# A change to a kernel

A Trainium2 kernel in raw Bass. Each change is traced through the code before it is run; then its result is given, and at the end why.

## The inputs

From the reference program:

~~~python
kernel_name = 'mk_gnn_resnorm_d2_gnn_r32_375d34'
~~~

The reference program's inputs, by name, type and shape:

~~~text
x: float32 [3125, 256]
src: int32 [53125]
dst: int32 [53125]
edge_weight: float32 [53125]
L0_gnn_W_self: float32 [3, 256, 256]
L0_gnn_W_neigh: float32 [3, 256, 256]
L0_gnn_bias: float32 [3, 256]
~~~

## The kernel

This version passes the check below. Parts that the changes do not touch are left out, as marked.

~~~python
from contextlib import ExitStack
import concourse.bass as bass
from concourse import mybir
ALU = mybir.AluOpType
ACT = mybir.ActivationFunctionType
# ... lines 6 to 11 stand in the diff
E = 53125
LAYERS = 3
NP = 125
NT = N // NP
G5 = 5
NG = N // G5
GT = NG // NT
WIN = 128
ROWS = E // NP
KT = D // 128
LO = 2048.0
CHUNKS = (7, 6, 6, 6)
CW = max(CHUNKS)
STARTS = [sum(CHUNKS[:c]) for c in range(len(CHUNKS))]
BANKS = (4, 3, 3, 3, 3, 3, 3, 3)
BANK_STARTS = [sum(BANKS[:u]) for u in range(len(BANKS))]
# ... lines 28 to 36 stand in the diff
EPS = 1e-5
MAGIC = 12582912.0
HI_MAX = 60000.0
SLOTS = 3
def before(v, period, slots):
    if v >= slots:
        return v - slots
    last = (period - 1) - ((period - 1 - v) % slots)
    return last - period
def after(engine, sem, count):
    if isinstance(count, int) and count <= 0:
        return
    engine.wait_ge(sem, count)
# ... lines 50 to 65 left out
def build(nc, x, pairs, dst, heads, ew, w_self, w_neigh, bias, bias_cols, out, feat_t, g_feat, g_matrix):
    with ExitStack() as ctx:
# ... lines 68 to 77 left out
        hot_mem = sb("hot", [128, 4 * NP * CW], F16)
        hot = hot_mem[:, :].rearrange("p (r s n) -> p r s n", r=2, s=2)
# ... lines 80 to 84 left out
        ident = sb("ident", [128, 128], F32)
# ... lines 86 to 89 left out
        rest_t = sb("rest", [128, 2 * D], F32)
        h_sb = sb("h", [NP, 2, D], F32)
        rest = rest_t[0:NP, :].rearrange("p (r f) -> p r f", r=2)
# ... lines 93 to 96 left out
        small = sb("small", [NP, 64], F32)
        general = sb("general", [1, 1], I32)
        ramp = early[:, 0:NP * CW].rearrange("p (v n) -> p v n", n=CW)
        key_src = early[:, NP * CW:NP * CW + NG]
        key_dst = early[:, NP * CW + NG:NP * CW + 2 * NG]
# ... lines 102 to 104 left out
        w1 = late[:, 0:KT * D].rearrange("p (k n) -> p k n", k=KT)
        bias_row = late[0:NP, KT * D:KT * D + D]
        ramp_d = late[:, 768:768 + D]
# ... lines 108 to 123 left out
        x_turned = area(11072, G5, KT * NP, counts_mem_wide[:, :].bitcast(F32))
        rest_all = area(12352, NT, D)
        lo_scale = tmp[:, 18752:18752 + D]
        work = hot_mem[:, :].bitcast(F32)
# ... lines 128 to 139 stand in the diff
        mix = ps("mix", [128, 512])
        built = [turn[1], mix]
        msg = [own[1], agg[0], own[0], agg[1]]
        rows_in, heads_in = sem("rows_in"), sem("heads_in")
        found_in, win_in, win_w_in = sem("found_in"), sem("win_in"), sem("win_w_in")
        bias_in, bias_row_in, wn_in, ws_in = sem("bias_in"), sem("bias_row_in"), sem("wn_in"), sem("ws_in")
        feat_loaded = [sem(f"feat_loaded{q}") for q in range(G5)]
        x_turned_stored = [sem(f"x_turned_stored{q}") for q in range(G5)]
# ... lines 148 to 154 left out
        hot_ok, summed, kept = sem("hot_ok"), sem("summed"), sem("kept")
        xt_kept, feat_read = sem("xt_kept"), sem("feat_read")
# ... lines 157 to 159 left out
        h_turned, ht_kept = sem("h_turned"), sem("ht_kept")
        late_ok, edges_ok, edges_turned, factor_ok, scattered, w1_ok = (
            sem("late_ok"), sem("edges_ok"), sem("edges_turned"), sem("factor_ok"), sem("scattered"), sem("w1_ok"))
        xb_ok, var_ok, root_ok, mixed, out_ok = (
            sem("xb_ok"), sem("var_ok"), sem("root_ok"), sem("mixed"), sem("out_ok"))
# ... lines 165 to 167 left out
        var2_ok, root2_ok, res_ok = sem("var2_ok"), sem("root2_ok"), sem("res_ok")
        x_tiles = x.rearrange("(r p b) f -> r p b f", r=G5, p=NP)
        out_tiles = out.rearrange("(r p b) f -> r p b f", r=G5, p=NP)
        self_w = w_self.rearrange("l (k p) n -> l p k n", p=128)
# ... lines 172 to 177 stand in the diff
            return feat_out[:, q, 0:KT * NP].rearrange("p (k n) -> p k n", k=KT)
        per_row = [len([b for b in range(G5) if b % SLOTS == q]) for q in range(SLOTS)]
        def nth(n, j, b):
            if b < 0:
# ... lines 182 to 218 left out
        @block.sync
        def _(sp):
            sp.dma_start(heads_i, heads.rearrange("(a r) -> a r", a=1).broadcast_to([NP, ROWS])
                         ).then_inc(heads_in, 16)
# ... lines 223 to 234 stand in the diff
                        for q in range(G5 if j == 0 else 0):
                            sp.wait_ge(x_turned_stored[q], 16 * G5)
                    elif n % 2 == 0:
                        for q in range(SLOTS):
                            sp.wait_ge(feat_stored[q], 16 * per_row[q] * (G5 * (layer - 1) + j + 1))
                    for b in range(G5):
                        q, slot = b % SLOTS, feat_in[:, b % SLOTS, :]
                        if n % 2 == 0:
                            q, slot = b, wide_slot(b)
                            if j > 0:
                                sp.wait_ge(feat_read, NT * n + G5 * (j - 1) + b + 1)
                            elif b < SLOTS:
                                sp.wait_ge(feat_read, NT * n + before(b, G5, SLOTS) + 1)
                            else:
                                out_q = (2, 0)[b - SLOTS]
                                sp.wait_ge(feat_stored[out_q], 16 * per_row[out_q] * G5 * layer)
                        elif j == 0 and b < SLOTS:
                            sp.wait_ge(feat_read, NT * n - G5 + b + 1)
                        else:
                            sp.wait_ge(feat_read, NT * n + G5 * j + before(b, G5, SLOTS) + 1)
                        sp.dma_start(slot[:, 0:KT * NP], feat_t[layer, G5 * j + b]).then_inc(feat_loaded[q], 16)
                        if n == 5:
                            if j == 0 and b < SLOTS:
                                sp.wait_ge(feat_read, NT * n)
                                sp.wait_ge(feat_stored[b], 16 * per_row[b] * G5 * (LAYERS - 1))
# ... lines 260 to 264 left out
            for layer in range(LAYERS):
                if layer:
                    load_features(layer, 2 * layer)
                    sp.wait_ge(feat_read, 2 * NT * layer)
                    sp.dma_start(ws[:, :, :], self_w[layer]).then_inc(ws_in, 16)
                load_features(layer, 2 * layer + 1)
                if layer + 1 < LAYERS:
                    sp.wait_ge(feat_read if layer else msg_ok, NT * (2 * layer + 1))
                    sp.dma_start(wn[:, :, :], neigh_w[layer + 1]).then_inc(wn_in, 16)
        @block.gpsimd
        def _(pool):
            nc.gpsimd.memset(ident[:, :], 0.0).then_inc(pool_step, 1)
# ... lines 277 to 300 left out
            def see_tile(layer, j, b):
                at = 2 * (NT * layer + G5 * j + b)
                pool.wait_ge(hi_ok, NT * layer + G5 * j + b + 1)
                pool.wait_ge(range_seen, at + 2)
                tile = messages[:, G5 * j + b, 0:D]
                nc.gpsimd.tensor_tensor(square[:, :], tile, tile, ALU.mult).then_inc(range_seen, 1)
                pool.wait_ge(range_seen, at + 3)
                nc.gpsimd.tensor_tensor(squares[:, :], squares[:, :], square[:, :], ALU.add).then_inc(range_seen, 1)
# ... lines 309 to 313 left out
            nc.gpsimd.memset(lo_scale, LO).then_inc(pool_step, 1)
            pool.wait_ge(pool_step, 2)
            def low(j):
                for b in range(G5):
                    pool.wait_ge(rest_ok, G5 * j + b + 1)
                    nc.gpsimd.tensor_tensor(messages[:, G5 * j + b, D:2 * D], rest_all[:, G5 * j + b, :], lo_scale,
                                            ALU.mult).then_inc(lo_ok, 1)
            rows(pool, low)
            see_range(0)
            pool.wait_ge(hot_ok, NC_ROW * G5)
# ... lines 324 to 327 left out
            pool.dma_start(bias_row, bias[LAYERS - 1:LAYERS, :].broadcast_to([NP, D])).then_inc(bias_row_in, 16)
            see_range(1)
            pool.wait_ge(bias_row_in, 16)
            def store_out(j, b):
                j, b = (j - 1, b + G5) if b < 0 else (j, b)
                pool.wait_ge(res_ok, G5 * j + b + 1)
                pool.dma_start(out_tiles[j, :, b, :], res_sb[:, b % 2, :]).then_inc(out_stored[b % 2], 16)
            def add_bias(j):
                for b in range(G5):
                    q = b % SLOTS
# ... lines 338 to 347 stand in the diff
            nc.gpsimd.memset(square[:, :], 0.0).then_inc(special_done, 1)
            def general_path():
                nc.gpsimd.iota(g_ramp, pattern=[[1, N]], base=0, channel_multiplier=0,
# ... lines 351 to 356 left out
                with pool.Fori(0, ROWS) as r:
# ... lines 358 to 377 left out
        def _(pe):
            pe.wait_ge(constants, 3)
            pe.wait_ge(wn_in, 16)
            def first_messages(j):
                def message(j, b):
                    j, b = (j - 1, b + G5) if b < 0 else (j, b)
                    pe.wait_ge(xt_kept, G5 * j + b + 1)
                    after(pe, rest_ok, G5 * j + before(b, G5, 4) + 1)
                    for k in range(KT):
                        ins = nc.tensor.matmul(msg[b % 4][0:NP, 0:D], halves(x_turned[:, b, :])[:, k, :],
                                               wn[:, k, :], start=(k == 0), stop=(k == KT - 1))
                    ins.then_inc(msg_ok, 1)
                for b in range(G5):
                    pe.wait_ge(feat_loaded[b], 16 * loaded(0, j, b))
                    after(pe, xt_kept, G5 * j + before(b, G5, 2) + 1)
                    for k in range(KT):
                        ins = nc.tensor.transpose(turn[b % 2][:, k * NP:(k + 1) * NP],
                                                  wide_slot(b)[0:NP, k * 128:(k + 1) * 128],
                                                  ident[0:NP, 0:NP])
                    ins.then_inc(feat_read, 1)
# ... lines 398 to 406 left out
            pe.wait_ge(xt_kept, NT)
            for bank, keys in ((own, vc), (turn, vd)):
                for t in range(5):
                    to = bank[t // 4][:, WIN * (t % 4):WIN * (t % 4) + NP]
                    ins = nc.tensor.transpose(to, keys[:, t, :], ident[0:NP, 0:NP])
            ins.then_inc(keys_turned, 1)
            pe.wait_ge(keys_kept, 4)
            def count(j, b, g):
                k = max(k for k in range(NB_TILE) if BANK_STARTS[k] <= g)
                u, at = b * NB_TILE + k, (g - BANK_STARTS[k]) * NP
                if g in STARTS:
                    pe.wait_ge(hot_ok, NC_ROW * j + b * len(CHUNKS) + STARTS.index(g) + 1)
# ... lines 419 to 423 left out
                ins = nc.tensor.matmul(built[u % 2][0:NP, at:at + NP], one[0], one[1],
                                       start=True, stop=True)
                if at == (BANKS[k] - 1) * NP:
                    ins.then_inc(summed, 1)
            for b in range(G5):
                for g in range(GT):
                    count(0, b, g)
            def turn_h(layer, j, b):
                t = NT * layer + G5 * j + b
                pe.wait_ge(h_ok, t + 1)
# ... lines 434 to 440 stand in the diff
                def mix_h(j, b):
                    t = G5 * j + b
                    pe.wait_ge(ht_kept, 2 * NT + t + 1)
                    after(pe, out_ok, t)
                    for k in range(KT):
                        ins = nc.tensor.matmul(mix[0:NP, 0:D], ut_sb[:, b % G5 % 2, k, :], w1[:, k, :],
                                               start=(k == 0), stop=(k == KT - 1))
                    ins.then_inc(mixed, 1)
                def turn_edges():
                    pe.wait_ge(edges_ok, 1)
                    for q, window in enumerate((win_w, win_s, win_j)):
                        ins = nc.tensor.transpose(turn[1][:, q * GW:(q + 1) * GW], window[0:GW, :],
                                                  ident[0:GW, 0:GW])
# ... lines 454 to 462 stand in the diff
                        tile = NT * layer + G5 * j + b
                        lagged = not (isinstance(j, int) and j == 0 and b == 0)
                        read, base = (own_read, 0) if layer == 2 else (h_ok, NT * layer)
                        after(pe, read, base + G5 * j + before(b, G5, 3) + 1)
                        if build:
                            pe.wait_ge(kept, NB_ROW * (j + 1))
                        g = 0
                        for q in range(NT):
                            if not lagged and q in (0, 4):
                                pe.wait_ge(lo_ok, NT * (layer + 1) - (3 if q == 0 else 0))
                            ins = nc.tensor.matmul(agg[b % 3][0:NP, :], counts[:, G5 * q + b, bass.ds(j * NP, NP)],
                                                   messages[:, q, :], start=(q == 0), stop=(q == NT - 1))
                            if q == NT - 1:
                                ins.then_inc(agg_ok, 1)
                            if q == 6:
                                pe.wait_ge(feat_loaded[b % SLOTS], 16 * loaded(n, j, b))
                                after(pe, read, base + G5 * j + before(b, G5, 2) + 1)
                                for k in range(KT):
# ... lines 481 to 497 stand in the diff
                if layer == 0:
                    row(0, build=True)
                    with pe.Fori(1, G5 - 1) as j:
                        row(j, build=True)
                    pe.wait_ge(kept, NB_ROW * G5)
                    row(G5 - 1)
                elif layer == 1:
                    row(0)
                    with pe.Fori(1, 3) as j:
                        row(j)
                    row(3, edges=True, scattering=True)
                    row(4, scattering=True)
# ... lines 510 to 520 stand in the diff
                def row(j):
                    first = isinstance(j, int) and j == 0
                    for b in range(G5):
                        if first and b == 0:
                            pe.wait_ge(h_ok, NT * layer - 1)
                        if first and b == 2:
                            turn_h(layer - 1, G5, -1)
                        pe.wait_ge(feat_loaded[b], 16 * loaded(n, j, b))
                        after(pe, rest_ok, NT * layer + G5 * j + before(b, G5, 4) + 1)
                        for k in range(KT):
                            ins = nc.tensor.matmul(msg[b % 4][0:NP, 0:D], halves(wide_slot(b))[:, k, :],
                                                   wn[:, k, :], start=(k == 0), stop=(k == KT - 1))
                        ins.then_inc(feat_read, 1)
                rows(pe, row)
            aggregate(0)
# ... lines 536 to 542 stand in the diff
                with pe.Fori(0, ROWS) as r:
                    pe.wait_ge(g_key_ok, r + 1)
                    nc.tensor.transpose(turn[0][0:NP, 0:NP], g_keys, ident[0:NP, 0:NP]).then_inc(g_keys_t, 1)
                pe.wait_ge(g_in, 32)
                banks = agg + own + turn + [mix]
                for layer in range(LAYERS):
                    with pe.Fori(0, ROWS) as r:
# ... lines 550 to 557 left out
                    with pe.Fori(0, NT) as t:
                        at = t + (NT * layer + 1)
                        pe.wait_ge(g_tile_in, at * 32)
                        pe.wait_ge(g_mean_ok, at)
                        for q, side in enumerate((g_h, g_mean)):
                            for k in range(KT):
                                ins = nc.tensor.transpose(agg[0][:, (2 * q + k) * NP:(2 * q + k + 1) * NP],
                                                          side[:, k * 128:(k + 1) * 128], ident[0:NP, 0:NP])
                        ins.then_inc(g_turned, 1)
                        pe.wait_ge(g_kept, at if layer < 2 else t * 2 + (2 * NT + 1))
                        for q in range(4):
                            ins = nc.tensor.matmul(own[0][0:NP, 0:D], g_t[:, q, :], (ws, wn)[q // 2][:, q % 2, :],
                                                   start=(q == 0), stop=(q == 3))
                        ins.then_inc(g_prod, 1)
                        if layer == 2:
                            pe.wait_ge(g_unit, t + 1)
                            for k in range(KT):
                                ins = nc.tensor.transpose(agg[0][:, k * NP:(k + 1) * NP],
                                                          g_mean[:, k * 128:(k + 1) * 128], ident[0:NP, 0:NP])
                            ins.then_inc(g_turned, 1)
                            pe.wait_ge(g_kept, t * 2 + (2 * NT + 2))
                            for k in range(KT):
                                ins = nc.tensor.matmul(own[1][0:NP, 0:D], g_t[:, k, :], w1[:, k, :],
                                                       start=(k == 0), stop=(k == 1))
                            ins.then_inc(g_prod, 1)
            if_general(pe, general_path)
        @block.scalar
        def _(act):
            act.dma_start(rows_a, dst[0:E].rearrange("(p n) -> p n", n=ROWS)).then_inc(rows_in, 16)
            act.dma_start(rows_b, dst[1:E + 1].rearrange("(p n) -> p n", n=ROWS)).then_inc(rows_in, 16)
            def hi_of(layer, j, b):
                nc.scalar.activation(messages[:, G5 * j + b, 0:D], msg[b % 4][0:NP, 0:D], ACT.Copy).then_inc(hi_ok, 1)
            def first_row(j):
# ... lines 591 to 594 left out
                for b in range(G5):
                    tile = G5 * j + b
                    act.wait_ge(feat_read, tile + 1)
                    after(act, x_turned_stored[b], 16 * j)
                    after(act, msg_ok, tile - G5 + 1)
                    nc.scalar.activation(x_turned[:, b, :], turn[b % 2][:, 0:KT * NP],
# ... lines 601 to 608 stand in the diff
                first_row(j)
            hi(G5, -1)
            act.wait_ge(keys_turned, 1)
            for bank, keys in ((own, key_src), (turn, key_dst)):
                nc.scalar.activation(keys[:, 0:4 * NP].rearrange("p (t g) -> p t g", t=4),
                                     bank[0][:, :].rearrange("p (t g) -> p t g", g=WIN)[:, :, 0:NP],
                                     ACT.Copy).then_inc(keys_kept, 1)
                nc.scalar.activation(keys[:, 4 * NP:NG], bank[1][:, 0:NP], ACT.Copy).then_inc(keys_kept, 1)
# ... lines 617 to 619 left out
            for b in range(G5):
                act.wait_ge(x_turned_stored[b], 16 * G5)
            def keep_counts(j, b, units):
                for u in units:
                    m = BANKS[u]
                    act.wait_ge(summed, NB_ROW * j + b * NB_TILE + u + 1)
                    nc.scalar.activation(counts[:, :, bass.ds(j * NP + b * GT + BANK_STARTS[u], m)],
                                         built[u % 2][0:NP, 0:m * NP].rearrange(
                                             "p (m k) -> p k m", m=m), ACT.Copy).then_inc(kept, 1)
            for b in range(G5):
                keep_counts(0, b, range(NB_TILE))
            def keep_h(layer, j, b):
                j, b = (j - 1, b + G5) if b < 0 else (j, b)
                q, t = b % SLOTS, NT * layer + G5 * j + b
                act.wait_ge(h_turned, t + 1)
                after(act, feat_stored[q], 16 * (nth(layer, j, b) - 1))
                for k in range(KT):
                    ins = nc.scalar.activation(out_slot(q)[:, k, :], turn[0][:, k * NP:(k + 1) * NP], ACT.Relu,
                                               bias=bias_t[:, layer, k:k + 1])
                ins.then_inc(ht_kept, 1)
                act.wait_ge(ht_kept, t + 1)
# ... lines 641 to 655 left out
            def keep_hi(layer):
                act.wait_ge(agg_ok, NT * layer)
                act.wait_ge(range_seen, 2 * NT * layer + 2)
                def row(j):
                    for b in range(G5):
                        act.wait_ge(feat_read, 2 * NT * layer + G5 * j + b + 1)
# ... lines 662 to 666 left out
            def keep_row(j):
                for b in range(G5):
                    if not (isinstance(j, int) and j == 0 and b == 0):
                        keep_h(1, j, b - 1)
            keep_row(0)
            with act.Fori(1, 3) as j:
                keep_row(j)
            act.wait_ge(edges_turned, 1)
            nc.scalar.activation(turned, turn[1][:, 0:3 * GW].rearrange("p (q g) -> p q g", q=3),
# ... lines 676 to 705 stand in the diff
                act.wait_ge(g_zeroed, 1)
                for half in range(2):
                    act.dma_start(g_matrix.rearrange("(p n) a -> p (n a)", n=1024)[:, half * 512:half * 512 + 512],
                                  g_zero[0:64, :]).then_inc(g_cleared, 16)
                act.wait_ge(g_cleared, 32)
                with act.Fori(0, ROWS) as r:
                    act.dma_start(g_pair, pairs[bass.ds(r * NP, NP), :]).then_inc(g_pair_in, 16)
                    act.dma_start(g_w, ew[bass.ds(r * NP, NP)].rearrange("(p a) -> p a", a=1)).then_inc(g_w_in, 16)
                    act.wait_ge(g_scat, r * 16 + 16)
                act.dma_start(w1, g_matrix.rearrange("(k p n) a -> p k (n a)", k=KT, p=128)).then_inc(g_in, 16)
                for layer in range(LAYERS):
                    with act.Fori(0, ROWS) as r:
                        act.dma_start(g_pair, pairs[bass.ds(r * NP, NP), :]).then_inc(g_pair_in, 16)
# ... lines 719 to 722 left out
                    to = out if layer == LAYERS - 1 else g_feat[layer]
                    with act.Fori(0, NT) as t:
                        act.dma_start(g_h, feat[bass.ds(t * NP, NP), :]).then_inc(g_tile_in, 16)
                        act.dma_start(g_x, x[bass.ds(t * NP, NP), :]).then_inc(g_tile_in, 16)
                        for q in range(2 if layer == 2 else 1):
                            act.wait_ge(g_turned, t + (NT * layer + 1) if layer < 2 else t * 2 + (2 * NT + 1 + q))
                            n = 4 if q == 0 else 2
                            nc.scalar.activation(g_t[:, 0:n, :],
                                                 agg[0][:, 0:n * NP].rearrange("p (q n) -> p q n", q=n),
                                                 ACT.Copy).then_inc(g_kept, 1)
# ... lines 733 to 737 left out
                        act.dma_start(to[bass.ds(t * NP, NP), :], g_st).then_inc(g_stored, 16)
# ... lines 739 to 742 left out
        def _(dve):
# ... lines 744 to 758 left out
            def first_rest(j, b):
                tile = G5 * j + b
                dve.wait_ge(hi_ok, tile + 1)
                v.tensor_tensor(rest_all[:, tile, :], msg[b % 4][0:NP, 0:D], messages[:, tile, 0:D],
                                ALU.subtract).then_inc(rest_ok, 1)
# ... lines 764 to 775 left out
            def split(layer, tile, b):
                dve.wait_ge(hi_ok, NT * layer + tile + 1)
                after(dve, lo_ok, NT * layer + tile - b + before(b, G5, 2) + 1)
                v.tensor_tensor(rest[:, b % 2, :], msg[b % 4][0:NP, 0:D], messages[:, tile, 0:D],
                                ALU.subtract).then_inc(rest_ok, 1)
                dve.wait_ge(rest_ok, NT * layer + tile + 1)
                v.tensor_scalar(messages[:, tile, D:2 * D], rest[:, b % 2, :], LO, None, ALU.mult).then_inc(lo_ok, 1)
# ... lines 783 to 810 left out
            step(v.scalar_tensor_tensor(out=vd, in0=vd, scalar=5.0, in1=jd, op0=ALU.mult, op1=ALU.add))
            step(v.scalar_tensor_tensor(out=vd, in0=vb, scalar=25.0, in1=vd, op0=ALU.mult, op1=ALU.add))
            step(v.scalar_tensor_tensor(out=vd, in0=vd, scalar=1.0, in1=va, op0=ALU.add, op1=ALU.mult))
            v.tensor_scalar(vd, vd, 1.0, None, ALU.subtract).then_inc(keys_ok, 1)
            step(v.scalar_tensor_tensor(out=slot_j, in0=jd, scalar=1.0, in1=va, op0=ALU.add, op1=ALU.mult))
            step(v.tensor_copy(win_s[:, :], f_src[:, 0, :]))
            step(v.tensor_scalar(win_j[:, :], slot_j[:, 0, :], 1.0, None, ALU.subtract))
            dve.wait_ge(keys_kept, 4)
# ... lines 819 to 839 stand in the diff
                                        op0=ALU.is_gt, op1=ALU.mult))
            step.done()
# ... lines 842 to 861 stand in the diff
            step.end_rows(2 * G5)
            dve.wait_ge(summed, NB_ROW * G5)
            dve.wait_ge(late_ok, 2)
            step(v.memset(win_k, 0.0))
            step(v.tensor_scalar(win_v, win_j[0:GW, :], 0.0, None, ALU.is_ge))
            step(v.scalar_tensor_tensor(out=win_v, in0=win_s[0:GW, :], scalar=float(D), in1=win_v,
                                        op0=ALU.is_lt, op1=ALU.mult))
            step(v.scalar_tensor_tensor(out=win_q, in0=win_s[0:GW, :], scalar=5.0, in1=win_j[0:GW, :],
                                        op0=ALU.mult, op1=ALU.add))
            step(v.scalar_tensor_tensor(out=win_k[:, 0:WIN], in0=win_q, scalar=1.0, in1=win_v,
                                        op0=ALU.add, op1=ALU.mult))
            step.done()
            split_rows(1)
            def last_use(i):
                mine = win_k[:, bass.ds(i, NL)].unsqueeze(2).broadcast_to([GW, NL, WIN])
                theirs = win_k[:, 0:WIN].unsqueeze(1).broadcast_to([GW, NL, WIN])
                step(v.tensor_tensor(same, mine, theirs, ALU.is_equal))
                step(v.tensor_tensor(same, same, slot_no.unsqueeze(1).broadcast_to([GW, NL, WIN]), ALU.mult))
# ... lines 880 to 887 stand in the diff
                    last_use((G5 * j + b) * NL)
                    make_h(1, j, b).then_inc(h_ok, 1)
            row1(0)
            with dve.Fori(1, 3) as j:
                row1(j)
            step.base += 3 * 5 * G5
            step.start, step.k = step.base, 0
            step(v.tensor_tensor(last[:, 0:WIN], last[:, 0:WIN], slot_no, ALU.is_equal))
            step(v.scalar_tensor_tensor(out=last[:, 0:WIN], in0=win_k[:, 0:WIN], scalar=0.5, in1=last[:, 0:WIN],
# ... lines 897 to 913 stand in the diff
                step(v.bn_stats(small[:, at:at + 6], value))
                v.memset(small[:, 60:61], 0.0)
                v.bn_aggr(small[:, at + 6:at + 8], small[:, at:at + 6]).then_inc(var, 1)
                dve.wait_ge(root, t + 1)
                step(v.reciprocal(small[:, at + 9:at + 10], small[:, at + 8:at + 9]))
            def nth2(j, b):
                return (3, 2)[b % 2] * j + b // 2 + 1
            def finish(j, b):
                j, b = (j - 1, b + G5) if b < 0 else (j, b)
                t = G5 * j + b
# ... lines 924 to 930 stand in the diff
            def row2(j):
                step.row(j, 7 * G5)
# ... lines 933 to 948 stand in the diff
            step.base, step.k = step.base + 5 * 7 * G5 - 2, 0
            step.start = step.base
            dve.wait_ge(range_seen, 2 * NT * LAYERS + 2)
            step(v.tensor_reduce(small[:, 42:43], squares[:, :], AX.X, ALU.add))
            step(v.tensor_scalar(small[:, 42:43], small[:, 42:43], HI_MAX * HI_MAX, None, ALU.is_lt))
            step(v.scalar_tensor_tensor(out=small[:, 43:44], in0=small[:, 41:42], scalar=1.0,
# ... lines 955 to 966 stand in the diff
                one(v.tensor_copy(g_c[:, 0:1], g_part))
                one(v.tensor_scalar(g_later, g_ramp[:, 0:NP], g_c[:, 0:1], None, ALU.is_gt))
                one.done()
                per = 7
                with dve.Fori(0, ROWS) as r:
# ... lines 972 to 975 left out
                    one(v.tensor_tensor(g_c[:, 3:4], g_c[:, 3:4], g_c[:, 4:5], ALU.mult))
# ... lines 977 to 980 left out
                    v.tensor_scalar(g_keys, g_zero[:, 0:NP], g_c[:, 5:6], None, ALU.add).then_inc(g_key_ok, 1)
# ... lines 982 to 985 left out
                    v.scalar_tensor_tensor(out=g_c[:, 10:11], in0=g_c[:, 6:7], scalar=float(D * D), in1=g_c[:, 5:6],
                                           op0=ALU.mult, op1=ALU.add).then_inc(g_step2, 1)
                    dve.wait_ge(g_step2, r + 1)
                    v.tensor_scalar(g_idx, g_c[:, 10:11], float(D * D), None, ALU.add).then_inc(g_idx_ok, 1)
# ... lines 990 to 999 left out
                for layer in range(LAYERS):
                    one(v.memset(g_sum, 0.0))
                    one.done()
                    with dve.Fori(0, ROWS) as r:
# ... lines 1004 to 1007 left out
                        v.tensor_scalar(g_hot, g_ramp, g_c[:, 1:2], None, ALU.is_equal).then_inc(g_hot_ok, 1)
                        banks = agg + own + turn + [mix]
                        for t in range(NT):
                            dve.wait_ge(g_summed, r * NT + (layer * ROWS * NT + t + 1))
                            v.tensor_tensor(g_sum[:, t, :], g_sum[:, t, :], banks[t % len(banks)][0:NP, 0:D + 1],
                                            ALU.add).then_inc(g_added, 1)
# ... lines 1014 to 1017 left out
                    with dve.Fori(0, NT) as t:
                        one.row(t, per)
                        at = t + (NT * layer + 1)
                        degrees = g_sum[:, t, D:D + 1]
                        one(v.tensor_scalar(g_c[:, 2:3], degrees, 1.0, None, ALU.max))
                        one(v.reciprocal(g_c[:, 3:4], g_c[:, 2:3]))
                        v.tensor_scalar(g_mean, g_sum[:, t, 0:D], g_c[:, 3:4], None, ALU.mult).then_inc(g_mean_ok, 1)
                        dve.wait_ge(g_prod, at if layer < 2 else t * 2 + (2 * NT + 1))
# ... lines 1026 to 1028 left out
                        else:
                            dve.wait_ge(g_tile_in, at * 32)
# ... lines 1031 to 1044 left out
def kernel(x, src, dst, edge_weight, L0_gnn_W_self, L0_gnn_W_neigh, L0_gnn_bias):
# ... lines 1046 to 1066 left out
    feat_t = nc.dram_tensor("feat_t", (LAYERS, NT, 128, KT * NP), F32, kind="Internal").ap()
    g_feat = [nc.dram_tensor(f"g_feat{q}", (N, D), F32, kind="Internal").ap() for q in range(LAYERS - 1)]
    g_matrix = nc.dram_tensor("g_matrix", (D * D, 1), F32, kind="Internal").ap()
    build(nc, *args, out, feat_t, g_feat, g_matrix)
    return run(nc, [arrays], core_ids=[0]).results[0]["out"]
~~~

## The check

Each version is built for the chip and then run in the instruction-level simulator with its race detector on. The run must end, and the outputs must be finite and agree with the reference within bounds. A version can fail by a data race, a semaphore race, a deadlock, NaN or inf, wrong values, a read of memory that it has not written, or a refusal by the build. The simulator fills memory that was never written with NaN and refuses most reads of bytes that still belong to an earlier tile. The race detector takes semaphore waits and drains, with what follows from them, as order. Queue order serves between TensorE's matmuls and transposes, except in the row-tile case below; on another engine it does not order a compute instruction's write after an earlier compute instruction's read, whatever the distance. It also counts as data races, when nothing orders them, two engines on one PSUM bank and 32-partition quadrant, reads included; two matmuls from different row tiles of one tiling mode into one bank and quadrant; and two Pool instructions in which different Q7 cores both read or both write the same 16 partitions, the cores being counted from each operand's start partition. A wait on an engine's compute instruction covers its earlier compute instructions. Most reads of SBUF or PSUM bytes last written under another tensor's name are refused, padding included.

## Change 1, to the kernel above

~~~diff
--- before.py
+++ after.py
@@ -6,6 +6,7 @@
 AX = mybir.AxisListType
 F32 = mybir.dt.float32
 F16 = mybir.dt.float16
+BF16 = mybir.dt.bfloat16
 I32 = mybir.dt.int32
 N = 3125
 D = 256
@@ -28,9 +29,10 @@
 NB_TILE = len(BANKS)
 NB_ROW = G5 * NB_TILE
 NC_ROW = G5 * len(CHUNKS)
-HEAD = 8
-EARLY_BANKS = 2
+BUILD_SUMS = 22
+EARLY_BANKS = 4
 GW = 56
+GH = GW // 2
 GS = 7
 NL = 9
 LW = 15 * NL
@@ -128,12 +130,13 @@
         same = hot_mem[0:GW, 0:NL * WIN].rearrange("p (i n) -> p i n", n=WIN)
         win_k, last = hot_mem[0:GW, 1152:1152 + LW], hot_mem[0:GW, 1288:1288 + LW]
         win_v, win_q = work[0:GW, 712:712 + WIN], work[0:GW, 840:840 + WIN]
-        factor = work[:, 712:712 + 2 * D].rearrange("p (q f) -> p q f", q=2)
-        turned = work[:, 1224:1224 + 3 * GW].rearrange("p (q g) -> p q g", q=3)
-        hot_j = work[:, 1392:1392 + 5 * GW].rearrange("p (g j) -> p g j", j=5)
+        factor = work[:, 712:712 + D].bitcast(BF16).rearrange("p (q f) -> p q f", q=2)
+        turned = work[:, 968:968 + 3 * GW].rearrange("p (q g) -> p q g", q=3)
+        hot_j = work[:, 1136:1136 + 5 * GW // 2].bitcast(BF16).rearrange("p (g j) -> p g j", j=5)
+        parts = hot_mem[:, 2552:2552 + 15 * GW].bitcast(BF16).rearrange("p (q g j) -> p q g j", q=3, j=5)
+        part = work[:, 1696:1696 + GW // 2].bitcast(BF16)
         ut_sb = work[:, 0:2 * D].rearrange("p (q k n) -> p q k n", q=2, k=KT)[:, :, :, 0:NP]
         res_sb = work[0:NP, 512:512 + 2 * D].rearrange("p (q f) -> p q f", q=2)
-        agg_sb = rest
         agg = [ps(f"agg{q}", [128, 512]) for q in range(3)]
         own = [ps(f"own{q}", [128, 512]) for q in range(2)]
         turn = [ps(f"turn{q}", [128, 512]) for q in range(2)]
@@ -172,6 +175,8 @@
         neigh_w = w_neigh.rearrange("l (k p) n -> l p k n", p=128)
         def wide_slot(q):
             return feat_in[:, q, :] if q < SLOTS else feat_out[:, (2, 0)[q - SLOTS], :]
+        def h_of(layer, b):
+            return rest[:, 1, :] if layer == 2 and b % G5 == 4 else h_sb[:, b % G5 % 2, :]
         def halves(slot):
             return slot[:, 0:KT * NP].rearrange("p (k n) -> p k n", k=KT)
         def out_slot(q):
@@ -223,12 +228,19 @@
             sp.dma_start(bias_t[:, :, :], bias_cols).then_inc(bias_in, 16)
             sp.dma_start(wn[:, :, :], neigh_w[0]).then_inc(wn_in, 16)
             sp.dma_start(ws[:, :, :], self_w[0]).then_inc(ws_in, 16)
-            def load_x(j):
+            def load_x(j, b):
+                after(sp, feat_read, G5 * j + b - G5 + 1)
+                sp.dma_start(wide_slot(b)[0:NP, :], x_tiles[j, :, b, :]).then_inc(feat_loaded[b], 16)
+            def store_x(j):
                 for b in range(G5):
-                    after(sp, feat_read, G5 * j + b - G5 + 1)
-                    sp.dma_start(wide_slot(b)[0:NP, :], x_tiles[j, :, b, :]).then_inc(feat_loaded[b], 16)
+                    sp.wait_ge(xt_kept, G5 * j + b + 1)
+                    sp.dma_start(feat_t[0, G5 * j + b], x_turned[:, b, :]).then_inc(x_turned_stored[b], 16)
+                    if j + 1 < G5:
+                        load_x(j + 1, b)
+            for b in range(G5):
+                load_x(0, b)
             for j in range(G5):
-                load_x(j)
+                store_x(j)
             def load_features(layer, n):
                 def load(j):
                     if n == 1:
@@ -338,10 +350,11 @@
                     pool.wait_ge(x_loaded[q], 16 * nth(0, j, b))
                     nc.gpsimd.tensor_tensor(feat_out[0:NP, q, :], feat_out[0:NP, q, :], bias_row,
                                             ALU.add).then_inc(xb_ok, 1)
-                    if not (isinstance(j, int) and b == 0):
-                        store_out(j, b - 1)
+                    if not (isinstance(j, int) and b < 2):
+                        store_out(j, b - 2)
                     see_tile(2, j, b)
             rows(pool, add_bias)
+            store_out(G5, -2)
             store_out(G5, -1)
             pool.wait_ge(out_stored[0], 16 * 15)
             pool.wait_ge(out_stored[1], 16 * 10)
@@ -434,7 +447,7 @@
                 after(pe, ht_kept, t)
                 for k in range(KT):
                     ins = nc.tensor.transpose(turn[0][:, k * NP:(k + 1) * NP],
-                                              h_sb[:, b % G5 % 2, k * 128:(k + 1) * 128], ident[0:NP, 0:NP])
+                                              h_of(layer, b)[:, k * 128:(k + 1) * 128], ident[0:NP, 0:NP])
                 ins.then_inc(h_turned, 1)
             def aggregate(layer):
                 n = 2 * layer + 1
@@ -454,9 +467,12 @@
                     ins.then_inc(edges_turned, 1)
                 def scatter(g):
                     pe.wait_ge(factor_ok, g + 1)
+                    if g == GH:
+                        pe.wait_ge(w1_ok, 2)
                     for k, bank in enumerate((mix, turn[1])):
-                        ins = nc.tensor.matmul(bank[:, 5 * g:5 * g + 5], factor[:, g % 2, k * 128:(k + 1) * 128],
-                                               hot_j[:, g, :], start=True, stop=True)
+                        to = bank[:, 0:3 * 5 * GH].rearrange("p (q c) -> p q c", q=3)[:, :, 5 * (g % GH):5 * (g % GH) + 5]
+                        ins = nc.tensor.matmul(to, factor[:, g % 2, k * 128:(k + 1) * 128],
+                                               parts[:, :, g, :], start=True, stop=True)
                     ins.then_inc(scattered, 1)
                 def row(j, build=False, edges=False, scattering=False):
                     for b in range(G5):
@@ -481,17 +497,17 @@
                                     ins = nc.tensor.matmul(own[b % 2][0:NP, 0:D], halves(feat_in[:, b % SLOTS, :])[:, k, :],
                                                            ws[:, k, :], start=(k == 0), stop=(k == KT - 1))
                                 ins.then_inc(feat_read, 1)
-                            if q == 12 and lagged:
+                            if q == (18 if layer == 2 else 12) and lagged:
                                 turn_h(layer, j, b - 1)
-                            if q == 20 and layer == 2 and lagged:
-                                mix_h(j, b - 1)
+                            if q == 10 and layer == 2 and not (isinstance(j, int) and j == 0 and b < 2):
+                                mix_h(j, b - 2)
                             if q == 16 and edges and b == 0:
                                 turn_edges()
                             if scattering and q >= 10 and q % 2 == 0 and (q - 10) // 2 < GS and not (j == 3 and b == 0):
                                 first = (G5 * (j - 3) + b - 1) * GS
                                 if first < GW:
                                     scatter(first + (q - 10) // 2)
-                            while build and q >= HEAD and g * (NT - HEAD) < (q - HEAD + 1) * GT:
+                            while build and g < GT and g * BUILD_SUMS < (q + 1) * GT:
                                 count(j + 1, b, g)
                                 g += 1
                 pe.wait_ge(ws_in, 16 * (layer + 1))
@@ -510,11 +526,12 @@
                 else:
                     rows(pe, row)
                 if layer == 2:
+                    mix_h(G5, -2)
+                    turn_h(2, G5, -1)
+                    mix_h(G5, -1)
                     pe.wait_ge(checks_ok, 1)
                     nc.tensor.matmul(turn[1][0:1, 0:2], small[:, 45:46], small[:, 43:45], start=True, stop=True
                                      ).then_inc(checked, 1)
-                    turn_h(2, G5, -1)
-                    mix_h(G5, -1)
             def messages_of(layer):
                 n = 2 * layer
                 pe.wait_ge(wn_in, 16 * (layer + 1))
@@ -536,7 +553,7 @@
             messages_of(1)
             aggregate(1)
             messages_of(2)
-            pe.wait_ge(w1_ok, 2)
+            pe.wait_ge(w1_ok, 4)
             aggregate(2)
             def general_path():
                 pe.wait_ge(g_const, 3)
@@ -601,8 +618,6 @@
                                          ACT.Copy).then_inc(xt_kept, 1)
                     if not (isinstance(j, int) and b == 0):
                         hi(j, b - 1)
-                    act.wait_ge(xt_kept, tile + 1)
-                    act.dma_start(feat_t[0, tile], x_turned[:, b, :]).then_inc(x_turned_stored[b], 16)
                 return hi
             hi = first_row(0)
             with act.Fori(1, G5) as j:
@@ -676,30 +691,24 @@
                                  ACT.Copy).then_inc(act_step, 1)
             keep_row(3)
             keep_row(4)
-            act.wait_ge(scattered, GW)
-            for k, bank in enumerate((mix, turn[1])):
-                nc.scalar.activation(w1[:, k, :], bank[:, 0:D], ACT.Copy).then_inc(w1_ok, 1)
             keep_hi(2)
-            def finish_ut(j, b):
-                j, b = (j - 1, b + G5) if b < 0 else (j, b)
-                t = G5 * j + b
-                act.wait_ge(h_turned, 2 * NT + t + 1)
-                after(act, mixed, G5 * j + before(b, G5, 2) + 1)
-                nc.scalar.activation(ut_sb[:, b % 2, :, :],
-                                     turn[0][:, 0:KT * NP].rearrange("p (k n) -> p k n", k=KT),
-                                     ACT.Copy).then_inc(ht_kept, 1)
-                act.wait_ge(var2_ok, t + 1)
-                nc.scalar.activation(small[:, 20:21], small[:, 19:20], ACT.Sqrt, bias=small[:, 40:41]
-                                     ).then_inc(root2_ok, 1)
+            def root(to, at, ok, count):
+                act.wait_ge(ok, count)
+                nc.scalar.activation(small[:, at + 1:at + 2], small[:, at:at + 1], ACT.Sqrt, bias=small[:, 40:41]
+                                     ).then_inc(to, 1)
             def row(j):
                 for b in range(G5):
+                    t = G5 * j + b
+                    root(root_ok, 7, var_ok, t + 1)
+                    act.wait_ge(h_turned, 2 * NT + t + 1)
+                    after(act, mixed, G5 * j + before(b, G5, 2) + 1)
+                    nc.scalar.activation(ut_sb[:, b % 2, :, :],
+                                         turn[0][:, 0:KT * NP].rearrange("p (k n) -> p k n", k=KT),
+                                         ACT.Copy).then_inc(ht_kept, 1)
                     if not (isinstance(j, int) and b == 0):
-                        finish_ut(j, b - 1)
-                    act.wait_ge(var_ok, G5 * j + b + 1)
-                    nc.scalar.activation(small[:, 8:9], small[:, 7:8], ACT.Sqrt, bias=small[:, 40:41]
-                                         ).then_inc(root_ok, 1)
+                        root(root2_ok, 19, var2_ok, t)
             rows(act, row)
-            finish_ut(G5, -1)
+            root(root2_ok, 19, var2_ok, NT)
             def general_path():
                 act.dma_start(g_bias, bias.rearrange("(a l) d -> a (l d)", a=1).broadcast_to([NP, LAYERS * D])
                               ).then_inc(g_in, 16)
@@ -819,21 +828,21 @@
             def degree_of(t, j):
                 step(v.tensor_scalar(no_use, slot_j[:, t, :], float(j + 1), 0.0, ALU.is_equal, ALU.add,
                                      accum_out=degree[:, G5 * t + j:G5 * t + j + 1]))
-            def make_hot(j, b, degrees=False):
-                for c, n in enumerate(CHUNKS):
-                    w = b * len(CHUNKS) + c
-                    after(dve, summed, NB_ROW * j + 2 * (w - 2) + 2)
-                    for q, keys in enumerate((key_src, key_dst)):
-                        ins = v.tensor_tensor(
-                            hot[:, w % 2, q, 0:NP * n].rearrange("p (v n) -> p v n", n=n), ramp[:, :, 0:n],
-                            keys[:, bass.ds(j * NP + b * GT + STARTS[c], n)].unsqueeze(1).broadcast_to([128, NP, n]),
-                            ALU.is_equal)
-                    ins.then_inc(hot_ok, 1)
-                    if degrees:
-                        for i in range(c, G5, len(CHUNKS)):
-                            degree_of(b, i)
-            for b in range(G5):
-                make_hot(0, b, degrees=True)
+            def make_hot(j, w, degrees=False):
+                b, c = divmod(w, len(CHUNKS))
+                n = CHUNKS[c]
+                after(dve, summed, NB_ROW * j + 2 * (w - 2) + 2)
+                for q, keys in enumerate((key_src, key_dst)):
+                    ins = v.tensor_tensor(
+                        hot[:, w % 2, q, 0:NP * n].rearrange("p (v n) -> p v n", n=n), ramp[:, :, 0:n],
+                        keys[:, bass.ds(j * NP + b * GT + STARTS[c], n)].unsqueeze(1).broadcast_to([128, NP, n]),
+                        ALU.is_equal)
+                ins.then_inc(hot_ok, 1)
+                if degrees:
+                    for i in range(c, G5, len(CHUNKS)):
+                        degree_of(b, i)
+            for w in range(NC_ROW):
+                make_hot(0, w, degrees=True)
             step(v.tensor_scalar(inv_deg[:, :], degree[:, :], 1.0, None, ALU.max))
             step(v.reciprocal(inv_deg[:, :], inv_deg[:, :]))
             step(v.scalar_tensor_tensor(out=inv_deg[:, :], in0=degree[:, :], scalar=0.0, in1=inv_deg[:, :],
@@ -842,20 +851,28 @@
             def make_h(layer, j, b):
                 t = NT * layer + G5 * j + b
                 dve.wait_ge(agg_ok, t + 1)
-                step(v.tensor_scalar(agg_sb[:, b % 2, :], agg[b % 3][0:NP, D:2 * D], 1.0 / LO, None, ALU.mult))
-                step(v.tensor_tensor(agg_sb[:, b % 2, :], agg_sb[:, b % 2, :], agg[b % 3][0:NP, 0:D], ALU.add))
+                agg_sb = rest[:, 0, :]
+                step(v.tensor_scalar(agg_sb, agg[b % 3][0:NP, D:2 * D], 1.0 / LO, None, ALU.mult))
+                step(v.tensor_tensor(agg_sb, agg_sb, agg[b % 3][0:NP, 0:D], ALU.add))
                 after(dve, h_turned, NT * layer + G5 * j + before(b, G5, 2) + 1)
-                return v.scalar_tensor_tensor(out=h_sb[:, b % 2, :], in0=agg_sb[:, b % 2, :],
+                return v.scalar_tensor_tensor(out=h_of(layer, b), in0=agg_sb,
                                               scalar=inv_deg[:, bass.ds(G5 * j + b, 1)], in1=own[b % 2][0:NP, 0:D],
                                               op0=ALU.mult, op1=ALU.add)
-            def row0(j):
+            def row0(j, last=False):
                 step.row(j, 2 * G5)
                 for b in range(G5):
-                    make_hot(j + 1, b)
+                    for w in range(4 * b + 2, 4 * b + 6):
+                        if w < NC_ROW:
+                            make_hot(j + 1, w)
+                        elif not last:
+                            make_hot(j + 2, w - NC_ROW)
                     make_h(0, j, b).then_inc(h_ok, 1)
+            for w in range(2):
+                make_hot(1, w)
             row0(0)
-            with dve.Fori(1, G5 - 1) as j:
+            with dve.Fori(1, G5 - 2) as j:
                 row0(j)
+            row0(G5 - 2, last=True)
             step.row(G5 - 1, 2 * G5)
             for b in range(G5):
                 make_h(0, G5 - 1, b).then_inc(h_ok, 1)
@@ -880,8 +897,8 @@
                 step(v.tensor_reduce(last[:, bass.ds(i, NL)], same, AX.X, ALU.max))
             def make_factor(g):
                 after(dve, scattered, g - 1)
-                v.tensor_scalar(factor[:, g % 2, :], ramp_d, turned[:, 1, g:g + 1], turned[:, 0, g:g + 1],
-                                ALU.is_equal, ALU.mult).then_inc(factor_ok, 1)
+                v.tensor_scalar(factor[:, g % 2, :], ramp_d, turned[:, 1, g:g + 1], None,
+                                ALU.is_equal).then_inc(factor_ok, 1)
             def row1(j):
                 step.row(j, 5 * G5)
                 for b in range(G5):
@@ -897,17 +914,33 @@
                                         op0=ALU.is_gt, op1=ALU.mult))
             dve.wait_ge(win_w_in, 16)
             v.tensor_tensor(win_w[0:GW, :], win_w[0:GW, :], last[:, 0:WIN], ALU.mult).then_inc(edges_ok, 1)
+            def join_parts(half):
+                dve.wait_ge(scattered, GH * (half + 1))
+                n = min(5 * GH, D - half * 5 * GH)
+                for k, bank in enumerate((mix, turn[1])):
+                    v.tensor_reduce(w1[:, k, bass.ds(half * 5 * GH, n)],
+                                    bank[:, 0:3 * 5 * GH].rearrange("p (q c) -> p c q", q=3)[:, 0:n, :],
+                                    AX.X, ALU.add).then_inc(w1_ok, 1)
             for t in range(3 * G5, NT):
                 if t == 3 * G5 + 1:
                     dve.wait_ge(act_step, 1)
                     for j in range(5):
                         ins = v.tensor_scalar(hot_j[:, :, j], turned[:, 2, :], float(j), None, ALU.is_equal)
                     step(ins)
+                    for q in range(3):
+                        step(v.tensor_copy(part, turned[:, 0, :]))
+                        step(v.tensor_tensor(parts[:, q], hot_j,
+                                             part.unsqueeze(2).broadcast_to([128, GW, 5]), ALU.mult))
+                        if q < 2:
+                            step(v.tensor_tensor(turned[:, 0, :], turned[:, 0, :], part, ALU.subtract))
                 first = (t - 3 * G5 - 1) * GS
+                if first == GH:
+                    join_parts(0)
                 if 0 <= first < GW:
                     for g in range(first, first + GS):
                         make_factor(g)
                 make_h(1, t // G5, t % G5).then_inc(h_ok, 1)
+            join_parts(1)
             step.done()
             split_rows(2)
             def norm(value, at, t, var, root):
@@ -924,7 +957,7 @@
                 r = res_sb[:, b % 2, :]
                 dve.wait_ge(mixed, t + 1)
                 after(dve, out_stored[b % 2], 16 * (nth2(j, b) - 1))
-                v.tensor_tensor(r, h_sb[:, b % 2, :], mix[0:NP, 0:D], ALU.add).then_inc(out_ok, 1)
+                v.tensor_tensor(r, h_of(2, b), mix[0:NP, 0:D], ALU.add).then_inc(out_ok, 1)
                 dve.wait_ge(out_ok, t + 1)
                 norm(r, 12, t, var2_ok, root2_ok)
                 v.tensor_scalar(r, r, small[:, 18:19], small[:, 21:22], ALU.subtract, ALU.mult).then_inc(res_ok, 1)
@@ -933,16 +966,16 @@
                 if not isinstance(j, int):
                     step.start = step.start - 2
                 for b in range(G5):
-                    if not (isinstance(j, int) and b == 0):
-                        finish(j, b - 1)
                     t = G5 * j + b
                     make_h(2, j, b).then_inc(own_read, 1)
                     dve.wait_ge(own_read, t + 1)
-                    z = h_sb[:, b % 2, :]
+                    z = h_of(2, b)
                     dve.wait_ge(xb_ok, t + 1)
                     step(v.tensor_tensor(z, z, feat_out[0:NP, b % SLOTS, :], ALU.add))
                     norm(z, 0, t, var_ok, root_ok)
                     v.tensor_scalar(z, z, small[:, 6:7], small[:, 9:10], ALU.subtract, ALU.mult).then_inc(h_ok, 1)
+                    if not (isinstance(j, int) and b == 0):
+                        finish(j, b - 1)
             row2(0)
             with dve.Fori(1, G5) as j:
                 row2(j)
@@ -955,12 +988,12 @@
                                         in1=small[:, 42:43], op0=ALU.add, op1=ALU.subtract))
             step(v.tensor_reduce(small[:, 44:45], degree[:, :], AX.X, ALU.add))
             v.memset(small[:, 45:46], 1.0).then_inc(checks_ok, 1)
+            finish(G5, -1)
             dve.wait_ge(checked, 1)
             step(v.tensor_scalar(small[0:1, 46:47], turn[1][0:1, 1:2], float(E), None, ALU.not_equal))
             step(v.tensor_scalar(small[0:1, 47:48], turn[1][0:1, 0:1], 0.0, None, ALU.is_gt))
             step(v.tensor_tensor(small[0:1, 46:47], small[0:1, 46:47], small[0:1, 47:48], ALU.max))
             v.tensor_copy(general[0:1, 0:1], small[0:1, 46:47]).then_inc(general_ok, 1)
-            finish(G5, -1)
             def general_path():
                 dve.wait_ge(g_const, 3)
                 one = Steps(dve, g_step)
~~~

### Trace

1. Diff hunks in order.
 - BF16 is added. BUILD_SUMS=22 replaces HEAD, EARLY_BANKS goes 2→4, and GH=28 is new.
 - In `hot_mem`, `factor` becomes bf16, `turned` and `hot_j` move, and `parts` and `part` are new; `agg_sb` becomes one slot of `rest`.
 - `h_of` puts tile b=4 of layer 2 in `rest[:, 1]`.
 - `load_x`/`store_x`: the `feat_t[0]` stores move from the scalar queue to sync.
 - Pool's `store_out` lags by two.
 - PE: `turn_h` uses `h_of`. `scatter` writes 3×5 columns. `mix_h` lags by two at q=10, `turn_h` of layer 2 is at q=18, the count pacing changes, the tail is reordered and `w1_ok` 4 is awaited.
 - ACT loses the `xt_kept` wait, the `feat_t[0]` stores and the `w1` copies, and its last loop is reordered.
 - DVE: `make_hot` works per chunk and runs two ahead. `make_h` uses one slot, `make_factor` has no weight, `join_parts` is new and `finish` follows the norm.

2. Layout, in fp32 words of `hot_mem` (3500 fp16 = 1750 words). `same` 0–576, `win_k` 576–643.5, `last` 644–711.5, `factor` 712–968 (2×256 bf16), `turned` 968–1136, `hot_j` 1136–1276 (280 bf16), `parts` 1276–1696 (840 bf16), `part` 1696–1724. Nothing overlaps except `win_v` and `win_q` under `factor`; these are read on DVE before many `step` waits. The views share one tensor name, so no foreign-name read arises.

3. Stores on sync. For tile t, SP waits `xt_kept` ≥ t+1, stores, then loads tile t+5 after `feat_read` ≥ t+1. ACT rewrites `x_turned[b]` after `x_turned_stored[b]` ≥ 16·j. Does dropping `act.wait_ge(xt_kept, tile + 1)` expose a read? ACT's only reader there was the moved DMA, and SP now makes that wait. At j=0 ACT waits for no store; at j=4 it waits for 64, which row 3 supplies. No cycle.

4. Hot chunks. NC_ROW=20 is even, so w%2 is stable over rows. Chunk w waits `40*j + 2*(w-2) + 2`. Chunk sizes 7,6,6,6 are bank pairs 4+3, 3+3, 3+3, 3+3, so this is exactly the end of chunk w-2. Row 1, w=0,1 wait 38 and 40, met by `count(0, …)`. Row j, b=4 gives w=18,19 of j+1 and 0,1 of j+2. With j=0, 1 and 2 this reaches rows 2, 3 and 4, and `last=True` stops row 3.
 Could w=4b+5 hold DVE for ever? It needs chunk 4b+3 counted inside PE tile b. The last g=24 passes at 528 < 25(q+1), so q=21. PE needs `h_ok` of tile b-1 at q=12, issued by DVE before those chunks. It closes.

5. Bank pacing. By q=11, 22g < 300 issues g≤13, which opens unit 4. Unit 3 ends at g=12 (q=10). The ACT lines using EARLY_BANKS, and the bank wait inside `count`, are left out. If four units precede `keep_h`, unit 4 reuses unit 2's bank, already kept, and PE reaches `turn_h` at q=12. The printed numbers fit without a cycle.

6. Single `agg_sb`. `make_h` of tile t+1 writes `rest[:, 0, :]`, which tile t's last instruction reads without a `step`. What orders write after read? PE tile t+1 calls `turn_h(layer, j, b - 1)` at q=12 or 18, which waits `h_ok` for tile t, and only q=24 increments `agg_ok`. DVE waits that `agg_ok`. At a layer's first tile PE has waited `lo_ok` for the split's reads. In layer 2 `own_read` is also waited directly. Ordered. The last tile of layers 0 and 1 used slot 0 before as well, so the split's first write meets the same bytes as before.

7. Weights split in three. `part` is bf16 of the fp32 weight, `parts[:, q] = hot_j * part`, and the remainder is taken in place; each is a `step`. Three 8-bit significands carry fp32's 24 bits, and `factor` is 0 or 1, so products are exact. Both matmul operands are bf16. The output takes 420 fp32 columns, inside a 512-column bank. Each `start=True` clears that bank's written bits, yet the Trainium skill's PSUM page says bits are cleared and not data; no scatter accumulates, so finished columns survive.

8. Scatter halves. t=16..19 make g=0..27, and PE issues them in the same tiles. At t=20 `join_parts(0)` waits 28, all issued before `agg_ok` of t=19. PE's `scatter(28)` waits `w1_ok` 2, so DVE reads and PE writes never meet in `mix` or `turn[1]`. t=23 ends at g=55. `join_parts(1)` waits 56 and takes min(140, 116)=116 columns; 140+116=256. Total `w1_ok` is 4, as PE awaits. The PSUM reads are fp32, and the `tensor_reduce` output is fp32 in SBUF. `factor` slots wait `scattered` g-1, which covers g-2.

9. Layer 2 order, DVE tile t: `make_h`, norm, `h_ok`, then `finish(t-1)`, which waits `mixed` t. PE issues `mix_h(t-1)` at tile t+1, q=10. Before that PE needs `own_read` of at most tile t (b=0 shares `own[0]` with b=4), already issued, and `out_ok` t-1 from `finish(t-2)`. `turn_h(t)` at q=18 needs `h_ok` t, issued. ACT: root t, copy t after `h_turned`, root2 t-1. ACT's copy at b=0 waits `mixed` 5j, which PE reaches at q=10, before `turn_h` of that tile at q=18. No cycle.

10. h slots. `finish(t-1)` reads after tile t was written. Slots run h0, h1, h0, h1, rest1, then h0, so neighbours always differ, also 4→0. Tile t+1 reuses tile t-1's slot only after the explicit `out_ok` wait and `h_turned`. `rest[:, 1]` does not meet `agg_sb` in slot 0.

11. Output. `finish(t)` at t=5j rewrites slot 0, last used by t-1; Pool issues that store at tile t+1 after `xb_ok`, which DVE has already awaited in tile t+1, and after `res_ok` of t-1. The stores of tiles 23 and 24 follow `rows`. The x-load waits are left out, but DVE's z reads keep their place before `h_ok`.

12. Tail. PE issues `mix_h(23)`, `turn_h(24)`, `mix_h(24)`, then waits `checks_ok`; DVE signals `checks_ok`, then runs `finish(24)`, then waits `checked`. `range_seen` needs Pool's last `see_tile`, behind `store_out(22)`, finished in tile 23. Step totals are 33 + 4·35 = 5·35 − 2, as written.

13. Weighing. No printed line gives a fault. The riskiest new access is the write to the single `agg_sb`, closed by `turn_h`'s `h_ok` wait ahead of `agg_ok`; next is `join_parts(0)`, closed by `w1_ok` 2. What stays open is the left-out use of EARLY_BANKS. The version is expected to pass.

Verdict before the run: it passes the check (chance of passing: 77 in 100).

### Result

The version passed the check.

## Why change 1 passed

A near version deadlocked:

~~~text
DeadlockException: Deadlock detected!
simulate(): machine quiescent with 10 timeline(s) still parked — deadlock:
  Core 0: PE waits for DVE, DVE waits for ACT, ACT waits for PE.
  The program has branches, so an instruction said to be still to come may never run.
  Core 0: PE is stuck at I-6323 (Matmult, kernel.py:531): checks_ok (Sem161) is 0 and must be >= 1. DVE I-10508 (Memset, kernel.py:990) would add 1, but comes 9 instructions after I-10492, where DVE is stuck.
[cut]
~~~

From that version to this one:

~~~diff
--- before.py
+++ after.py
@@ -528,9 +528,9 @@
                 if layer == 2:
                     mix_h(G5, -2)
+                    turn_h(2, G5, -1)
+                    mix_h(G5, -1)
                     pe.wait_ge(checks_ok, 1)
                     nc.tensor.matmul(turn[1][0:1, 0:2], small[:, 45:46], small[:, 43:45], start=True, stop=True
                                      ).then_inc(checked, 1)
-                    turn_h(2, G5, -1)
-                    mix_h(G5, -1)
             def messages_of(layer):
                 n = 2 * layer
@@ -989,4 +989,5 @@
             step(v.tensor_reduce(small[:, 44:45], degree[:, :], AX.X, ALU.add))
             v.memset(small[:, 45:46], 1.0).then_inc(checks_ok, 1)
+            finish(G5, -1)
             dve.wait_ge(checked, 1)
             step(v.tensor_scalar(small[0:1, 46:47], turn[1][0:1, 1:2], float(E), None, ALU.not_equal))
@@ -994,5 +995,4 @@
             step(v.tensor_tensor(small[0:1, 46:47], small[0:1, 46:47], small[0:1, 47:48], ALU.max))
             v.tensor_copy(general[0:1, 0:1], small[0:1, 46:47]).then_inc(general_ok, 1)
-            finish(G5, -1)
             def general_path():
                 dve.wait_ge(g_const, 3)
~~~

The place most easily broken is the end of layer 2. ACT's `row` takes `root(root2_ok, 19, var2_ok, t)`, the root for tile t-1, only after `act.wait_ge(h_turned, 2 * NT + t + 1)`. For tile 24, PE must therefore turn tile 24 before ACT gives DVE the root that `finish` of tile 23 needs. DVE sets `checks_ok` only after that `finish`.

The line that keeps it right is `turn_h(2, G5, -1)` ahead of `pe.wait_ge(checks_ok, 1)`. Its own waits are `h_ok` for tile 24, which DVE gives before `finish(j, b - 1)`, and `ht_kept` through tile 23, which ACT's copy of that tile gives, so the turn can proceed.

The near version has the turn after that wait. Its message reports PE stuck at I-6323 with `checks_ok` 0. The memset I-10508 lies 9 instructions beyond I-10492, where DVE is stuck, and DVE waits for ACT and ACT for PE. That is this cycle; I-10492 is likely the reciprocal behind `root2_ok`, since DVE waits for ACT there; the cut message prints no name for it.

The rule comes from the code's waits and the message: each engine holds at its wait in program order. Moving `finish(G5, -1)` ahead of `checked` does not break the cycle by itself, since DVE is stuck before both positions.

On a chip. No chip run of this version is shown, and a pass in the simulator leaves that open.

The trace in hindsight. The forecast was right. Steps 9 and 12 decided it, but only in halves: 9 lists ACT's order "root t, copy t after `h_turned`, root2 t-1", and 12 lists PE's tail order. Neither joins them at tile 24, and step 13 ranks `agg_sb` as the main risk.

Step 2 is false at "Nothing overlaps except `win_v` and `win_q`": `res_sb` takes words 512–1024, covering `factor` at 712–968 and part of `turned`, and `ut_sb` takes 0–512 under `same`. Layer 2 writes them only after PE's `w1_ok` 4, so no fault follows.

The other counts recompute: q=21 for g=24, 420 columns, 140+116=256, 33+140=173.

Step 5 rested on left-out lines about EARLY_BANKS; the pass settles that doubt for the simulator.

To carry over. When a software pipeline's lag is changed on several engines, follow the last tile's waits through every engine, and check that no one-off wait in the tail precedes an instruction which another engine's lagged step still needs, where the signal waited for comes only behind that step.
